# A change to a kernel

A Trainium2 kernel in raw Bass. Each change is traced through the code before it is run; then its result is given, and at the end why.

## The inputs

From the reference program:

~~~python
kernel_name = 'mk_vit_tower_d1_tok_img1024_r4_3bfeac'
~~~

The reference program's inputs, by name, type and shape:

~~~text
x: float32 [16, 4, 128, 256]
L0_tok_w1: float32 [32, 128]
L0_tok_b1: float32 [32]
L0_tok_w2: float32 [512, 32]
L0_tok_b2: float32 [512]
L0_attn_W_qkv: float32 [768, 256]
L0_attn_b_qkv: float32 [768]
L0_attn_W_o: float32 [256, 256]
L0_attn_b_o: float32 [256]
L0_ffn_gate_w: float32 [64, 256]
L0_ffn_gate_bias: float32 [64]
L0_ffn_eg_w: float32 [64, 128, 256]
L0_ffn_eu_w: float32 [64, 128, 256]
L0_ffn_ed_w: float32 [64, 256, 128]
L0_ffn_sg_w: float32 [256, 256]
L0_ffn_su_w: float32 [256, 256]
L0_ffn_sd_w: float32 [256, 256]
~~~

## The kernel

This version passes the check below. Parts that the changes do not touch are left out, as marked.

~~~python
import concourse.bass as bass
from concourse import mybir
from contextlib import ExitStack
F32 = mybir.dt.float32
BF16 = mybir.dt.bfloat16
I32 = mybir.dt.int32
ALU = mybir.AluOpType
ACT = mybir.ActivationFunctionType
AX = mybir.AxisListType.X
SP, PE, POOL = mybir.EngineType.SP, mybir.EngineType.PE, mybir.EngineType.Pool
SCALAR, VECTOR = mybir.EngineType.Activation, mybir.EngineType.DVE
P = 128
NB = 16
NG = 4
D = 256
KT = D // P
TOKENS = NB * P
HID = 32
HEADS, HD = 16, 16
GH = 4
NGRP = HEADS // GH
E, INTER, TOPK = 64, 128, 6
EG, TOPG = 8, 4
EPS = 1e-5
BIG = 3.0e38
NEG = -1.0e30
REGION = TOKENS + P
SLOTS = E * REGION
ROW = D + 2
W_AT, TO_AT = D, D + 1
NTILES = (TOKENS * TOPK - E) // P + E
U = 12
TURNS = -(-NTILES // U)
FULL = TOKENS * TOPK // P // U
NT = TURNS * U
NTAB = NT + 2
RING = 8
NY = 4
NFIN = 6
NROW = 4
TAIL_AHEAD = 2
DEAD = 20
NOWHERE = 1 << 30
WCOLS = KT * 2 * INTER + D
_at = 0
C_AT = {}
for _name, _n in (("ident", P), ("causal", P), ("before", P), ("half", 2), ("ebase", E),
                  ("dest", NB * TOPK), ("spill", 1 + NY), ("upto", E), ("tile", NTAB)):
    C_AT[_name] = (_at, _n)
    _at += _n
C_COLS = _at
def wait(eng, sem, n):
    if not isinstance(n, int) or n > 0:
        eng.wait_ge(sem, n)
def build(nc, x, w1t, b1, w2t, b2, wqkv, bqkv, wo, bo, gate, gbias, sgu, sd, wexp, const, out):
    ds = bass.ds
    slots_dram = nc.dram_tensor("slot_rows", (SLOTS + DEAD * P, ROW), F32, kind="Internal").ap()
    y_dram = nc.dram_tensor("y_rows", (TOKENS * TOPK + NY * P, D), F32, kind="Internal").ap()
    with ExitStack() as ctx:
        def sb(name, shape, dt=F32):
            return ctx.enter_context(nc.sbuf_tensor(name, shape, dt))
        def psum(name):
            return ctx.enter_context(nc.psum_tensor(name, [P, 512], F32))
        def sem(name):
            return ctx.enter_context(nc.semaphore(name))
        const_sb = sb("const_sb", [P, C_COLS])
        def c(name, rows=P):
            at, n = C_AT[name]
            return const_sb[0:rows, at:at + n]
        ident = c("ident")
        ident_b = sb("ident_b", [P, P], BF16)
        causal_b = sb("causal_b", [P, GH, P], BF16)
        before_b = sb("before_b", [P, P], BF16)
        ones_b = sb("ones_b", [P, P], BF16)
        upto_b = sb("upto_b", [E, E], BF16)
        w1_sb = sb("w1_sb", [P, HID])
        b1_sb = sb("b1_sb", [HID, 1])
        w2_sb = sb("w2_sb", [HID, NG, P])
# ... lines 79 to 115 left out
        ont = sb("ont", [P, KT, P])
        row = sb("row", [P, NROW - 2, TOPK, ROW])
        gth = sb("gth", [P, E])
        score = sb("score", [P, E])
        gmx = sb("gmx", [P, EG + TOPG])
        gmx8 = sb("gmx8", [P, 8])
        gmr = sb("gmr", [P, EG + TOPG])
        gsel = sb("gsel", [P, EG])
        masked = sb("masked", [P, 2, E + 2])
        top8 = sb("top8", [P, 8])
        topr = sb("topr", [P, E + 2])
        tsum = sb("tsum", [P, 1])
        tinv = sb("tinv", [P, 2])
        sel_b = sb("sel_b", [P, 2, E], BF16)
        selsum = sb("selsum", [P, E + 1], BF16)
        key0 = sb("key0", [P, E])
        key = sb("key", [P, E])
        key8 = sb("key8", [P, 8])
        wraw = sb("wraw", [P, TOPK])
        wjunk = sb("wjunk", [P, TOPK, E])
        slot_ix = sb("slot_ix", [P, NROW, TOPK], I32)
        cnt_i = sb("cnt_i", [E, 2], I32)
        n_f = sb("n_f", [E, 1])
        n_first = sb("n_first", [1, 1])
        nt_f = sb("nt_f", [E, 4])
        nt_b = sb("nt_b", [E, 1], BF16)
        cum = sb("cum", [E, 1])
        past = sb("past", [E, NTAB])
        tab = sb("tab", [1, 5, NTAB])
        tabf = sb("tabf", [1, NTAB + 1])
        tab_i = sb("tab_i", [1, NTAB, 4], I32)
        rank_i = sb("rank_i", [1, NTAB], I32)
        slot_i = sb("slot_i", [1, NTAB + U], I32)
        live = sb("live", [1, TURNS + 1])
        last_turn = sb("last_turn", [1, 1], I32)
        wring = sb("wring", [P, RING, WCOLS])
        xring = sb("xring", [P, U, ROW])
        y = sb("y", [P, NY, D])
        pads = sb("pads", [P, 1 + NY, ROW])
        early_rows = xring[:].rearrange("p (i k) n -> p i k n", k=TOPK)
        def row_of(img):
            n = img % NROW
            return row[:, n, :, :] if n < NROW - 2 else early_rows[:, n - NROW + 2, :, :]
        spare = wring[:].rearrange("p r n -> p (r n)")
        junk = spare[:, 0:NG * D]
        flat = x_sb[:].rearrange("p b g d -> p (b g d)")
        x2t_all = x_sb[:].rearrange("p b g d -> p (b g) d")
        at = NB * D
        sth = flat[:, at:at + 2 * 2 * D].rearrange("p (m n) -> p m n", m=2)
        at += 2 * 2 * D
        sht = flat[:, at:at + 4 * 2 * D].rearrange("p (t m n) -> p t m n", t=2, m=2)
        at += 4 * 2 * D
        fin_sb = flat[:, at:at + NFIN * TOPK * D].rearrange("p (i k n) -> p i k n", k=TOPK, n=D)
        xt = prob[:, :, 0:KT, :]
        silu, hm, ht = probt[:, :, 0, :], probt[:, :, 1, :], probt[:, :, 2, :]
        ps = [psum(f"ps{i}") for i in range(8)]
        psQ, psO, psA, psX, psC = ps[0:4], ps[4], ps[5], ps[6], ps[7]
        psS, psT = ps[0:2], ps[2:4]
        psG, psU, psD, psL = ps[0:2], ps[2:4], ps[4:6], ps[4:8]
        s = {}
        def S(name):
            if name not in s:
                s[name] = sem(name)
            return s[name]
        weights_in = {name: S(f"{name}_in") for name in ("w1", "b1", "w2", "b2", "wqkv", "bqkv", "wo", "bo", "gbias",
                                                         "gate", "sgu", "sd")}
        const_in = S("const_in")
        x_in = [S(f"x_in{i}") for i in range(7)]
        for name in ("consts_ready", "sum_act", "sum_dve", "tok_chain", "tok_hid", "tok_tanh",
                     "tok_h", "bv_spread", "bv_projected", "bias_joined", "tok_w", "tok_shift", "tok_exp",
                     "mix_chain", "ln1_done", "xn_transposed", "xnt_ready", "qk_done", "q_ready", "k_ready",
                     "qk_bias", "v_done", "v_ready", "scores_done", "nmax_ready", "exp_done",
                     "prob_transposed", "probt_ready", "pv_done", "ot_ready", "ot_turned", "c2_chain", "o_ready",
                     "o_transposed", "ont_ready", "bias_added", "proj_done", "ln_chain", "x2_ready", "var_ready", "root_ready", "var_eps", "half_set",
                     "x2_transposed", "x2t_ready", "gate_done", "gate_tanh", "g_chain", "score_read", "sel_ready",
                     "pos_done", "key_read", "d_chain", "pool_step", "gu_done", "gu_silu", "sh_chain", "counted",
                     "shared_done", "h2_ready", "row_ready", "t_chain", "t_count", "t_cum", "t_past", "t_rows",
                     "tab_ready", "xt_done", "xt_ready",
                     "up_done", "silu_done", "h_ready", "h_turned", "ht_ready", "down_done", "pads_zero", "pads_ready", "y_ready",
                     "fin_half", "fin_pair", "fin_ready"):
            S(name)
        scattered = [S(f"scattered{i}") for i in range(NROW)]
        padded = S("padded")
        w_in = [S(f"w_in{q}") for q in range(U)]
        xt_in = [S(f"xt_in{q}") for q in range(U)]
        y_out = [S(f"y_out{a}") for a in range(NY)]
        stored = S("stored")
        fin_in = [S(f"fin_in{j}") for j in range(NFIN)]
        block = ctx.enter_context(nc.Block())
        def image_loop(eng, step, first, last):
            for b in range(first, last + 1):
                step(b, b % 2)
        PARTS = ((0, 1), (1, 4), (4, 8), (8, 12), (12, NB))
        PART_AT = {0: 2, 3: 3, 7: 4}
        ACT_SUMS = {-3: (0, 1, 2), -1: (4, 5), 0: (8,), 1: (9,), 2: (10, 11), 3: (12,), 4: (13,), 5: (14,), 6: (15,)}
        DVE_SUMS = {-3: (3,), -1: (6, 7)}
        def part_at(part):
            bank, col = ((psA, 0), (psX, 0), (psC, 0), (psC, E), (psC, E))[part]
            n = PARTS[part][1] - PARTS[part][0]
            return bank[0:HID, col:col + n], bank[:, col:col + NG * n]
        TABLES = 4
        MUL_AT = {2: 1, 8: 2, 13: 3}
        def has(b, lo=0, hi=NB - 1):
            return not isinstance(b, int) or lo <= b <= hi
        def tile_loop(eng, engine, step, first, drain):
            for t in range(first, 0):
                step(0, t, t, False)
            for i in range(FULL):
                for q in range(U):
                    step(i, q, U * i + q, False)
            last = eng.value_load(last_turn[0:1, 0:1], min_val=FULL - 1, max_val=TURNS - 1)
            with eng.Fori(FULL, TURNS) as i:
                with eng.If(i < last + 1):
                    for q in range(U):
                        step(i, q, U * i + q, False)
            for q in range(drain):
                step(last + 1, q, U * last + (U + q), True)
            return last
        def loaded(src, engine, most):
            why = "the table's making bounds it for any counts"
            _, vals = nc.values_load_multi_w_load_instructions(src, engines=[engine], min_val=0, max_val=max(most),
                                                               skip_runtime_bounds_check_because=why)
            return [nc.s_assert_within(v, 0, m, skip_runtime_bounds_check_because=why)
                    for v, m in zip(vals, most)]
        @block.sync
        def _(sp):
            def load_image(j):
                sp.dma_start(x_sb[:, j, :, :], x[j].rearrange("g c d -> c g d")).then_inc(x_in[j], 16)
            load_image(0)
            sp.dma_start(w1_sb[:], w1t).then_inc(weights_in["w1"], 16)
            sp.dma_start(b1_sb[:], b1).then_inc(weights_in["b1"], 16)
            sp.dma_start(w2_sb[:], w2t).then_inc(weights_in["w2"], 16)
            sp.dma_start(b2_sb[:], b2).then_inc(weights_in["b2"], 16)
            load_image(1)
            sp.dma_start(const_sb[:], const).then_inc(const_in, 16)
            load_image(2)
            load_image(3)
            sp.dma_start(wqkv_sb[:], wqkv).then_inc(weights_in["wqkv"], 16)
            sp.dma_start(bqkv_sb[:], bqkv).then_inc(weights_in["bqkv"], 16)
            sp.dma_start(wo_sb[:], wo).then_inc(weights_in["wo"], 16)
            sp.dma_start(bo_sb[:], bo.to_broadcast([P, D])).then_inc(weights_in["bo"], 16)
            for j in range(1, 4):
                sp.dma_start(x_sb[:, 4 * j:4 * j + 4, :, :].rearrange("p b g d -> p (b g) d"),
                             x[4 * j:4 * j + 4].rearrange("b g c d -> c (b g) d")).then_inc(x_in[3 + j], 16)
            sp.dma_start(gbias_sb[:], gbias.to_broadcast([P, E])).then_inc(weights_in["gbias"], 16)
            sp.dma_start(gate_sb[:], gate).then_inc(weights_in["gate"], 16)
            sp.dma_start(sgu_sb[:], sgu).then_inc(weights_in["sgu"], 16)
            sp.dma_start(sd_sb[:], sd).then_inc(weights_in["sd"], 16)
            sp.wait_ge(S("pads_ready"), 1)
            sp.dma_start(slots_dram[0:SLOTS, :].rearrange("(e r) n -> r e n", e=E)[0:P],
                         pads[:, 0:1, :].to_broadcast([P, E, ROW])).then_inc(padded, 16)
            for k in range(0, DEAD, NY):
                sp.dma_start(slots_dram[SLOTS + k * P:SLOTS + (k + NY) * P, :].rearrange("(a r) n -> r a n", a=NY),
                             pads[:, 1:1 + NY, :]).then_inc(padded, 16)
            sp.wait_ge(padded, 16 + 16 * (DEAD // NY))
            for n in range(NROW):
                sp.wait_ge(scattered[n], 16 * TOPK * NB // NROW)
            sp.wait_ge(S("tab_ready"), TABLES)
            def load_tile(i, q, t, tail):
                u, uq = t + 1, (q + 1) % U
                at, slot, ex, fresh = loaded(tab_i[0:1, ds(u, 1), :].rearrange("p a b -> p (a b)"), SP,
                                             (SLOTS + (DEAD - 1) * P, RING - 1, E - 1, 1))
                wait(sp, S("down_done"), u - RING + 1)
                sp.dma_start(wring[:, ds(slot, 1), :], wexp[ds(ex, 1)].rearrange("a p d -> p a d"),
                             cond=fresh).then_inc(w_in[uq], 16)
                wait(sp, y_out[uq % NY], 16 * (U // NY * (i + (q + 1) // U - 1) + uq // NY + 1))
                sp.dma_start(xring[:, uq, :], slots_dram[ds(at, P), :]).then_inc(xt_in[uq], 16)
            last = tile_loop(sp, SP, load_tile, -1, 0)
            sp.wait_ge(xt_in[0], 16 * last + 32)
            sp.wait_ge(w_in[0], 16 * last + 32)
            for a in range(NY):
                sp.wait_ge(y_out[a], 16 * (U // NY) * last + 16 * (U // NY))
            for b in range(NB):
                wait(sp, S("fin_ready"), b - NFIN + 1)
                sp.dma_start(fin_sb[:, b % NFIN, :, :].rearrange("p k d -> p (k d)"),
                             y_dram[b * P * TOPK:(b + 1) * P * TOPK, :].rearrange(
                                 "(p k) d -> p (k d)", k=TOPK)).then_inc(fin_in[b % NFIN], 16)
        @block.gpsimd
        def _(pool):
            pool.wait_ge(const_in, 16)
            nc.gpsimd.memset(pads[:], 0.0).then_inc(S("pads_zero"), 1)
            pool.wait_ge(S("pads_zero"), 1)
            nc.gpsimd.tensor_copy(pads[:, :, TO_AT:TO_AT + 1].rearrange("p a o -> p (a o)").bitcast(I32),
                                  c("spill").bitcast(I32)).then_inc(S("pads_ready"), 1)
            def roots(lo, hi, n):
                nc.gpsimd.tensor_scalar(rv[:, lo:hi], mv[:, lo:hi, 1], EPS, None, ALU.add).then_inc(S("var_eps"), 1)
                pool.wait_ge(S("var_eps"), n)
                nc.gpsimd.tensor_tensor(rs[:, lo:hi], rv[:, lo:hi], minus_half[:, lo:hi], ALU.pow).then_inc(
                    S("root_ready"), 1)
            nc.gpsimd.memset(minus_half[:], -0.5).then_inc(S("half_set"), 1)
            pool.wait_ge(S("half_set"), 1)
            for n in range(2):
                pool.wait_ge(S("var_ready"), n + 1)
                roots(n, n + 1, n + 1)
            pool.wait_ge(S("bias_joined"), 1)
            def step(b, par):
                v, e = b + 1, b - 3
                def scatter(choices):
                    for k in choices:
                        nc.gpsimd.indirect_dma_start(
                            out=slots_dram,
                            out_offset=bass.IndirectOffsetOnAxis(ap=slot_ix[:, e % NROW, k:k + 1], axis=0),
                            in_=row_of(e)[:, k, :], in_offset=None).then_inc(scattered[e % NROW], 16)
                if has(v):
                    pool.wait_ge(S("ln1_done"), v + 1)
                    nc.gpsimd.tensor_tensor(h_all[:, v, :], h_all[:, v, :], bo_sb[:], ALU.add).then_inc(
                        S("bias_added"), 1)
                ahead = TAIL_AHEAD if b == NB else 0
                if ahead:
                    pool.wait_ge(S("row_ready"), e + 1)
                    scatter(range(ahead))
                if -2 < b <= NB:
                    pool.wait_ge(S("var_ready"), b + 4 if b < 0 else 2 * b + 4 if b <= 12 else b + 16)
                    roots(0 if has(b + 3) else 1, 2 if has(b - 1) else 1, b + 4)
                if has(e):
                    pool.wait_ge(S("row_ready"), e + 1)
                    pool.sem_inc(S("pool_step"), 1)
                    scatter(range(ahead, TOPK))
            image_loop(pool, step, -2, NB + 2)
            pool.wait_ge(S("tab_ready"), TABLES)
            def scatter_tile(i, q, t, tail):
                a = q % NY
                turn = U // NY * i + q // NY
                pool.wait_ge(S("y_ready"), t + 1)
                wait(pool, y_out[a], 16 * turn)
                pool.sem_inc(S("pool_step"), 1)
                nc.gpsimd.indirect_dma_start(
                    out=y_dram,
                    out_offset=bass.IndirectOffsetOnAxis(ap=xring[:, q, TO_AT:TO_AT + 1].bitcast(I32), axis=0),
                    in_=y[:, a, :], in_offset=None, bounds_check=TOKENS * TOPK + NY * P - 1,
                    oob_is_err=False).then_inc(y_out[a], 16)
            tile_loop(pool, POOL, scatter_tile, 0, 0)
        @block.scalar
        def _(act):
            summed = [0]
            def sum_image(b):
                act.wait_ge(x_in[min(b, 3 + b // 4)], 16)
                if summed[0]:
                    act.wait_ge(S("sum_act"), summed[0])
                summed[0] += 1
                nc.scalar.activation(junk, x_sb[:, b, :, :].rearrange("p g d -> p (g d)"), ACT.Identity,
                                     accum_out=xsum[:, b:b + 1]).then_inc(S("sum_act"), 1)
            def mixing_tanh(part):
                lo, hi = PARTS[part]
                act.wait_ge(S("tok_hid"), 2 * part + 1)
                nc.scalar.activation(gel[:, 3, lo:hi], gel[:, 2, lo:hi], ACT.Tanh, scale=0.7978845608028654).then_inc(
                    S("tok_tanh"), 1)
            def mixing_exp(part):
                lo, hi = PARTS[part]
                act.wait_ge(S("tok_shift"), part + 1)
                nc.scalar.activation(wexpd[:, lo:hi, :], wshift[:, lo:hi, :], ACT.Exp).then_inc(S("tok_exp"), 1)
            sum_image(0)
            mixing_tanh(0)
            sum_image(1)
            mixing_exp(0)
            sum_image(2)
            def shared_silu(j):
                for m in range(2):
                    act.wait_ge(S("gu_done"), 4 * j + m + 1)
                    wait(act, S("sh_chain"), 2 * (j - 1) + m + 1)
                    nc.scalar.activation(sth[:, m, :], psG[m][:], ACT.Silu).then_inc(S("gu_silu"), 1)
            def step(b, par):
                a, v, cc, d, q = b + 2, b + 1, b - 1, b - 2, 1 - par
                if b == 1:
                    mixing_exp(2)
                def exp(img, g):
                    n, sp = NGRP * img + g, g % 2
                    act.wait_ge(S("nmax_ready"), n + 1)
                    wait(act, S("prob_transposed"), n - 1)
                    for j in range(GH):
                        last = nc.scalar.activation(prob[:, sp, j, :], psQ[g][:, j * P:(j + 1) * P], ACT.Exp,
                                                    bias=nmax[:, g, j:j + 1])
                    last.then_inc(S("exp_done"), 1)
                def turn(g):
                    n, sp = NGRP * b + g, g % 2
                    act.wait_ge(S("prob_transposed"), n + 1)
                    wait(act, S("pv_done"), n - 1)
                    nc.scalar.copy(probt[:, sp].rearrange("p a k -> p (a k)"), psQ[g][:]).then_inc(
                        S("probt_ready"), 1)
                def keys(m):
                    for half in range(2):
                        last = nc.scalar.activation(kpair[:, par, m, half, :], psA[:, (2 + m) * P:(3 + m) * P],
                                                    ACT.Identity, bias=bk_half[:, m, half:half + 1],
                                                    scale=c("half")[:, half:half + 1])
                    last.then_inc(S("k_ready"), 1)
                def queries(m):
                    nc.scalar.activation(qt[:, par, m, :], psA[:, m * P:(m + 1) * P], ACT.Identity,
                                         bias=bq_small[:, m:m + 1], scale=HD ** -0.5).then_inc(S("q_ready"), 1)
# ... lines 404 to 414 left out
                for img in ACT_SUMS.get(b, ()):
                    sum_image(img)
                if b > 1 and b - 1 in PART_AT:
                    mixing_exp(PART_AT[b - 1])
                if has(d):
# ... lines 420 to 456 left out
                if b in PART_AT:
                    mixing_tanh(PART_AT[b])
                if isinstance(b, int) and b == NB + 1:
                    shared_silu(0)
            image_loop(act, step, -2, NB + 1)
            act.wait_ge(S("tab_ready"), TABLES)
            nc.scalar.activation(silu[:, 0, :], silu[:, 1, :], ACT.Silu)
            def tile_step(i, q, t, tail):
                u = t + 1
                if not tail:
                    act.wait_ge(S("xt_done"), u + 1)
                    wait(act, S("up_done"), u - 1)
                    nc.scalar.copy(xt[:, (q + 1) % 2].rearrange("p a k -> p (a k)"),
                                   psT[(q + 1) % 2][:, 0:D]).then_inc(S("xt_ready"), 1)
                if has(t, 0, NT) and not tail:
                    act.wait_ge(S("up_done"), t + 1)
                    wait(act, S("h_ready"), t - 1)
                    nc.scalar.activation(silu[:, q % 2, :], psS[q % 2][:, 0:INTER], ACT.Silu).then_inc(
                        S("silu_done"), 1)
                if has(t - 1, 0, NT):
                    act.wait_ge(S("h_turned"), t)
                    wait(act, S("down_done"), t - 2)
                    nc.scalar.copy(ht[:, (q + 1) % 2, :], ps[4 + (q + 1) % 2][:, 0:P]).then_inc(S("ht_ready"), 1)
            tile_loop(act, SCALAR, tile_step, -1, 1)
            for j in range(1, 4):
                shared_silu(j)
# ... lines 483 to 487 left out
        def _(dve):
            tok = [0]
            def link(ins, chain, base, count):
                count[0] += 1
                ins.then_inc(S(chain), 1)
                dve.wait_ge(S(chain), base + count[0])
            def start(chain):
                dve.sem_clear(S(chain))
                return [0]
            nc.vector.memset(ones_b[:], 1.0)
            nc.vector.memset(selsum[:, 0:E], 0.0)
            nc.vector.memset(selsum[:, E:E + 1], float(DEAD - NY))
            nc.vector.memset(gmx[:, EG:], BIG)
            nc.vector.memset(masked[:, :, E:], BIG)
# ... lines 502 to 506 left out
            def sum_image(b):
                dve.wait_ge(x_in[min(b, 3 + b // 4)], 16)
                nc.vector.reduce_sum(xsum[:, b:b + 1], x_sb[:, b, :, :].rearrange("p g d -> p (g d)"),
                                     axis=AX).then_inc(S("sum_dve"), 1)
            def lk(ins):
                link(ins, "tok_chain", 0, tok)
            def hidden(part):
                lo, hi = PARTS[part]
                at = part_at(part)[0]
                dve.wait_ge(weights_in["b1"], 16)
                dve.wait_ge(S("tok_h"), part + 1)
                g = [gel[:, k, lo:hi] for k in range(5)]
                lk(nc.vector.tensor_scalar(g[0], at, 1.0 / D, b1_sb[:, 0:1], ALU.mult, ALU.add))
                lk(nc.vector.tensor_tensor(g[1], g[0], g[0], ALU.mult))
                lk(nc.vector.tensor_scalar(g[1], g[1], 0.044715, 1.0, ALU.mult, ALU.add))
                nc.vector.tensor_tensor(g[2], g[0], g[1], ALU.mult).then_inc(S("tok_hid"), 1)
            def constants():
                dve.wait_ge(const_in, 16)
                nc.vector.tensor_copy(ident_b[:], ident)
                for k in range(GH):
                    nc.vector.tensor_copy(causal_b[:, k, :], c("causal"))
                nc.vector.tensor_copy(before_b[:], c("before"))
                nc.vector.tensor_copy(upto_b[:], c("upto", E)).then_inc(S("consts_ready"), 1)
            def gelu(part):
                lo, hi = PARTS[part]
                g = [gel[:, k, lo:hi] for k in range(5)]
                dve.wait_ge(S("tok_tanh"), part + 1)
                nc.vector.scalar_tensor_tensor(out=g[4], in0=g[3], scalar=1.0, in1=g[0],
                                               op0=ALU.add, op1=ALU.mult).then_inc(S("tok_hid"), 1)
            def shift(part):
# ... lines 537 to 540 left out
                lk(nc.vector.scalar_tensor_tensor(
                    out=wtok[:, lo:hi, :], in0=at.rearrange("p (g b) -> p b g", g=NG), scalar=0.5,
                    in1=b2_sb[:].unsqueeze(1).to_broadcast([P, n, NG]), op0=ALU.mult, op1=ALU.add))
                lk(nc.vector.tensor_reduce(wsm[:, 0, lo:hi], wtok[:, lo:hi, :], axis=AX, op=ALU.max))
                nc.vector.tensor_tensor(wshift[:, lo:hi, :], wtok[:, lo:hi, :],
                                        wsm[:, 0, lo:hi].unsqueeze(2).to_broadcast([P, n, NG]),
                                        ALU.subtract).then_inc(S("tok_shift"), 1)
            def weights(part):
                lo, hi = PARTS[part]
                n = hi - lo
                dve.wait_ge(S("tok_exp"), part + 1)
                lk(nc.vector.tensor_reduce(wsm[:, 1, lo:hi], wexpd[:, lo:hi, :], axis=AX, op=ALU.add))
                lk(nc.vector.reciprocal(wsm[:, 2, lo:hi], wsm[:, 1, lo:hi]))
                lk(nc.vector.tensor_tensor(wtok[:, lo:hi, :], wexpd[:, lo:hi, :],
                                           wsm[:, 2, lo:hi].unsqueeze(2).to_broadcast([P, n, NG]), ALU.mult))
# ... lines 556 to 560 left out
            def image(t, img):
                return t[:, ds(img, 1), :].rearrange("p a d -> p (a d)")
            def mix(a, g):
                hb = image(h_all, a)
                xg = x_sb[:, ds(a, 1), g, :].rearrange("p a d -> p (a d)")
                wg = wtok[:, ds(a, 1), g:g + 1].rearrange("p a d -> p (a d)")
                if g == 0:
                    dve.sem_clear(S("mix_chain"))
                    nc.vector.tensor_scalar(hb, xg, wg, None, ALU.mult).then_inc(S("mix_chain"), 1)
                    return
                dve.wait_ge(S("mix_chain"), g)
                nc.vector.scalar_tensor_tensor(out=hb, in0=xg, scalar=wg, in1=hb, op0=ALU.mult,
                                               op1=ALU.add).then_inc(S("mix_chain"), 1)
            def apply(src, dst, which):
                return nc.vector.tensor_scalar(dst, src, mv[:, which, 0:1], rs[:, which:which + 1],
                                               ALU.subtract, ALU.mult)
            def nmax_of(b, g):
                dve.wait_ge(S("scores_done"), NGRP * b + g + 1)
                nc.vector.tensor_reduce(nmax[:, g, :], psQ[g][:].rearrange("p (a k) -> p a k", a=GH), axis=AX,
                                        op=ALU.max, negate=True).then_inc(S("nmax_ready"), 1)
            o3 = psX[:].rearrange("p (h d) -> p h d", d=2 * HD)
            def den_of(cc):
                dve.wait_ge(S("ot_turned"), cc + 1)
                nc.vector.reciprocal(rden[:], o3[:, :, HD:HD + 1].rearrange("p h o -> p (h o)")).then_inc(
                    S("c2_chain"), 1)
            def normalise(cc):
                dve.wait_ge(S("c2_chain"), cc + 1)
                wait(dve, S("o_transposed"), cc)
                nc.vector.tensor_tensor(o_sb[:].rearrange("p (h d) -> p h d", d=HD), o3[:, :, 0:HD],
                                        rden[:].unsqueeze(2).to_broadcast([P, HEADS, HD]), ALU.mult).then_inc(
                    S("o_ready"), 1)
            ROUTE = 12
            def route(d, q, k):
# ... lines 594 to 599 left out
                if k == 1:
                    dve.wait_ge(S("score_read"), d + 1)
                else:
                    dve.wait_ge(S("g_chain"), k - 1)
                mk = masked[:, q, :]
                def done(ins):
                    ins.then_inc(S("g_chain"), 1)
                if k == 1:
                    done(nc.vector.tensor_reduce(gmx[:, 0:EG], score[:].rearrange("p (g e) -> p g e", g=EG),
                                                 axis=AX, op=ALU.max))
                elif k == 2:
                    done(nc.vector.max(gmx8[:], gmx[:]))
# ... lines 612 to 623 left out
                elif k == 8:
                    nc.vector.tensor_scalar(sel_b[:, q, :], topr[:, 0:E], -BIG, None, ALU.is_equal).then_inc(
                        S("sel_ready"), 1)
                    done(nc.vector.reduce_sum(tsum[:], top8[:, 2:8], axis=AX))
                elif k == 9:
                    done(nc.vector.tensor_scalar(tsum[:], tsum[:], 1e-8, None, ALU.add))
                elif k == 10:
                    done(nc.vector.reciprocal(tinv[:, q:q + 1], tsum[:]))
                elif k == 11:
                    at = C_AT["dest"][0]
                    done(nc.vector.tensor_copy(
                        row_of(d)[:, :, TO_AT:TO_AT + 1].rearrange("p k o -> p (k o)").bitcast(I32),
                        const_sb[:, ds(at + TOPK * d, TOPK)].bitcast(I32)))
                elif k == ROUTE:
                    pass
            def place(d, q, k):
# ... lines 640 to 651 left out
                elif k == 3:
                    dve.wait_ge(S("d_chain"), 2)
                    nc.vector.tensor_scalar(slot_ix[:, d % NROW, :], key8[:, 0:TOPK], 1.0, None, ALU.subtract)
                elif k == 4:
                    nc.vector.tensor_tensor(wjunk[:], key[:].unsqueeze(1).to_broadcast([P, TOPK, E]),
                                            key8[:, 0:TOPK].unsqueeze(2).to_broadcast([P, TOPK, E]),
                                            ALU.is_equal).then_inc(S("d_chain"), 1)
                elif k == 5:
                    dve.wait_ge(S("d_chain"), 3)
                    nc.vector.tensor_tensor(wjunk[:], wjunk[:], masked[:, q, 0:E].unsqueeze(1).to_broadcast([P, TOPK, E]),
                                            ALU.mult).then_inc(S("d_chain"), 1)
                elif k == 6:
                    dve.wait_ge(S("d_chain"), 4)
                    nc.vector.reduce_sum(wraw[:], wjunk[:], axis=AX).then_inc(S("d_chain"), 1)
                elif k == 7:
                    dve.wait_ge(S("d_chain"), 5)
                    nc.vector.tensor_scalar(row_of(d)[:, :, W_AT:W_AT + 1].rearrange("p k o -> p (k o)"), wraw[:],
                                            tinv[:, q:q + 1], None, ALU.mult).then_inc(S("row_ready"), 1)
            def shared_mul(j):
                for m in range(2):
                    dve.wait_ge(S("gu_silu"), 2 * j + m + 1)
                    dve.wait_ge(S("gu_done"), 4 * j + 3 + m)
                    wait(dve, S("shared_done"), 4 * (j - 1))
                    nc.vector.tensor_tensor(sht[:, j % 2, m, :], sth[:, m, :], psU[m][:], ALU.mult).then_inc(
                        S("sh_chain"), 1)
            def shared_out(j):
                for n in range(4):
                    hb = h_all[:, 4 * j + n, :]
                    dve.wait_ge(S("shared_done"), 4 * j + n + 1)
                    nc.vector.tensor_tensor(hb, hb, psD[n % 2][:, 0:D], ALU.add).then_inc(S("h2_ready"), 1)
            def step(b, par):
# ... lines 683 to 717 left out
                if b == 0:
                    hidden(2)
                lo, hi = 0 if has(a) else 1, 2 if has(cc) else 1
                ln = [0]
                def norm_step(ins):
                    ins.then_inc(S("ln_chain"), 1)
                    ln[0] += 1
# ... lines 725 to 761 left out
                if has(cc):
                    dve.wait_ge(S("root_ready"), b + 4)
                    wait(dve, scattered[cc % NROW], 16 * TOPK * (cc // NROW))
                    apply(image(h_all, cc).unsqueeze(1).to_broadcast([P, TOPK, D]), row_of(cc)[:, :, 0:D], 1).then_inc(S("x2_ready"), 1)
                if b in PART_AT:
                    gelu(PART_AT[b])
                if b > 1 and b - 1 in PART_AT:
                    weights(PART_AT[b - 1])
            def first_norm(n):
                mix(n, 0)
                for g in range(1, NG):
                    mix(n, g)
                dve.wait_ge(S("mix_chain"), NG)
                nc.vector.bn_stats(st[:, n, :], image(h_all, n)).then_inc(S("ln_chain"), 1)
                dve.wait_ge(S("ln_chain"), n + 1)
                nc.vector.bn_aggr(mv[:, n, :], st[:, n, :]).then_inc(S("var_ready"), 1)
            def first_apply(n):
                dve.wait_ge(S("root_ready"), n + 1)
                apply(image(h_all, n), xn[:, n, :], n).then_inc(S("ln1_done"), 1)
# ... lines 781 to 801 left out
            def lt(ins):
                link(ins, "t_chain", 0, tn)
# ... lines 804 to 811 left out
            nc.vector.tensor_copy(nt_b[:], nt_f[:, 1:2]).then_inc(S("t_rows"), 1)
            dve.wait_ge(S("t_cum"), 1)
            lt(nc.vector.tensor_copy(cum[:], psX[0:E, 0:1]))
            nc.vector.tensor_scalar(past[:], c("tile", E), cum[:, 0:1], None, ALU.is_ge).then_inc(S("t_rows"), 1)
            dve.wait_ge(S("t_past"), 1)
            ex, before, rank = (psX[0:1, k * NTAB:(k + 1) * NTAB] for k in range(3))
            lt(nc.vector.tensor_tensor(tab[:, 1, :], c("tile", 1), before, ALU.subtract))
            lt(nc.vector.tensor_scalar(tab[:, 1, :], tab[:, 1, :], float(P), None, ALU.mult))
            lt(nc.vector.scalar_tensor_tensor(out=tab[:, 4, :], in0=psC[0:1, 0:NTAB], scalar=n_first[:, 0:1],
                                              in1=tab[:, 1, :], op0=ALU.add, op1=ALU.subtract))
            lt(nc.vector.scalar_tensor_tensor(out=tab[:, 2, :], in0=ex, scalar=float(REGION), in1=tab[:, 4, :],
                                              op0=ALU.mult, op1=ALU.add))
            lt(nc.vector.tensor_scalar(tab[:, 3, :], tab[:, 2, :], float(SLOTS + (DEAD - 1) * P), None, ALU.min))
            nc.vector.tensor_copy(tab_i[:, :, 0], tab[:, 3, :]).then_inc(S("tab_ready"), 1)
            nc.vector.tensor_scalar(tab_i[:, :, 2], ex, float(E - 1), None, ALU.min).then_inc(S("tab_ready"), 1)
            lt(nc.vector.tensor_copy(rank_i[:], rank))
            lt(nc.vector.tensor_copy(tabf[:, 1:NTAB + 1], rank))
            nc.vector.tensor_single_scalar(tab_i[:, :, 1], rank_i[:], RING - 1, ALU.bitwise_and)
            lt(nc.vector.tensor_single_scalar(slot_i[:, 2:NTAB + 2], rank_i[:], RING - 1, ALU.bitwise_and))
            nc.vector.tensor_tensor(tab_i[:, :, 3], tabf[:, 1:NTAB + 1], tabf[:, 0:NTAB],
                                    ALU.not_equal).then_inc(S("tab_ready"), 1)
            lt(nc.vector.tensor_scalar(live[:], psX[0:1, 0:NTAB:U][:, 0:TURNS + 1], float(E), None, ALU.is_lt))
            lt(nc.vector.reduce_sum(live[:, 0:1], live[:, 0:TURNS], axis=AX))
            nc.vector.tensor_scalar(last_turn[:], live[:, 0:1], -1.0, None, ALU.add).then_inc(S("tab_ready"), 1)
            dve.wait_ge(S("tab_ready"), TABLES)
            shared_mul(0)
            shared_out(0)
            def tile_step(i, q, t, tail):
                if not tail:
                    dve.wait_ge(xt_in[q], 16 * i + 16)
                    dve.wait_ge(S("silu_done"), t + 1)
                    wait(dve, S("h_turned"), t - 1)
                    nc.vector.tensor_tensor(hm[:, q % 2, :], silu[:, q % 2, :], psS[q % 2][:, INTER:2 * INTER],
                                            ALU.mult).then_inc(S("h_ready"), 1)
                v, a = t - 2, (q - 2) % NY
                if has(v, 0, NT):
                    dve.wait_ge(S("down_done"), t - 1)
                    turn = U // NY * i + (q - 2) // NY
                    wait(dve, y_out[a], 16 * turn)
                    nc.vector.tensor_scalar(y[:, a, :], ps[6 + q % 2][:, 0:D],
                                            xring[:, (q - 2) % U, W_AT:W_AT + 1], None,
                                            ALU.mult).then_inc(S("y_ready"), 1)
            tile_loop(dve, VECTOR, tile_step, 0, 2)
            for b in range(NB + 2):
                if b in MUL_AT:
                    shared_mul(MUL_AT[b])
                if b < NB:
                    f = fin_sb[:, b % NFIN, :, :]
                    dve.wait_ge(fin_in[b % NFIN], 16 * (b // NFIN) + 16)
                    nc.vector.tensor_tensor(f[:, 0:3, :], f[:, 0:3, :], f[:, 3:6, :], ALU.add).then_inc(
                        S("fin_half"), 1)
                if b >= 2:
                    f = fin_sb[:, (b - 2) % NFIN, :, :]
                    dve.wait_ge(S("fin_pair"), 2 * (b - 2) + 2)
                    nc.vector.tensor_tensor(h_all[:, b - 2, :], f[:, 0, :], f[:, 2, :], ALU.add).then_inc(
                        S("fin_ready"), 1)
                if 1 <= b <= NB:
                    f = fin_sb[:, (b - 1) % NFIN, :, :]
                    dve.wait_ge(S("fin_half"), b)
                    nc.vector.tensor_tensor(f[:, 0, :], f[:, 0, :], f[:, 1, :], ALU.add).then_inc(S("fin_pair"), 1)
                    if b - 1 < 4:
                        dve.wait_ge(S("h2_ready"), b)
                        rest = h_all[:, b - 1, :]
                    else:
                        dve.wait_ge(S("shared_done"), b)
                        rest = psL[(b - 1) % 4][:, 0:D]
                    nc.vector.tensor_tensor(f[:, 2, :], f[:, 2, :], rest, ALU.add).then_inc(S("fin_pair"), 1)
        @block.tensor
        def _(pe):
            def mm(*a, **k):
                return nc.tensor.matmul(*a, **k)
            def both(dst, lhs, rhs):
                for k in range(KT):
                    last = mm(dst, lhs(k), rhs(k), start=k == 0, stop=k == KT - 1)
                return last
            def mixing_in(part):
                lo, hi = PARTS[part]
                at = part_at(part)[0]
                pe.wait_ge(weights_in["w1"], 16)
                for name, sums in (("sum_act", ACT_SUMS), ("sum_dve", DVE_SUMS)):
                    pe.wait_ge(S(name), sum(img < hi for part_of in sums.values() for img in part_of))
                mm(at, w1_sb[:], xsum[:, lo:hi], start=True, stop=True).then_inc(S("tok_h"), 1)
            def mixing_out(part):
                lo, hi = PARTS[part]
                n, at = hi - lo, part_at(part)[1]
                pe.wait_ge(weights_in["w2"], 16)
                pe.wait_ge(S("tok_hid"), 2 * part + 2)
                for g in range(NG):
                    last = mm(at[:, g * n:(g + 1) * n], w2_sb[:, g, :], gel[:, 4, lo:hi], start=True, stop=True)
                last.then_inc(S("tok_w"), 1)
# ... lines 902 to 905 left out
            def shared_up(j, m):
                pe.wait_ge(S("x2t_ready"), 4 * j + 4)
                x4 = x2t_all[:, 4 * j:4 * j + 4, :]
                both((psG + psU)[m][:], lambda k: sgu_sb[:, k, m * P:(m + 1) * P],
                     lambda k: x4[:, :, k * P:(k + 1) * P]).then_inc(S("gu_done"), 1)
            def shared_down(j):
                pe.wait_ge(S("sh_chain"), 2 * j + 2)
                for n in range(4):
                    wait(pe, S("h2_ready"), 4 * j + n - 1)
                    both(psD[n % 2][:, 0:D], lambda k: sht[:, j % 2, k, n * P:(n + 1) * P],
                         lambda k: sd_sb[:, k, :]).then_inc(S("shared_done"), 1)
            FIRST_CHUNK = {(NB, 2): 0, (NB, 3): 1, (NB + 1, 2): 2, (NB + 2, 1): 3}
            def shared_between(b, k):
                part = FIRST_CHUNK.get((b, k)) if isinstance(b, int) else None
                if part is not None:
                    shared_up(0, part)
            def step(b, par):
# ... lines 923 to 944 left out
                def turn(g):
                    n, sp = NGRP * b + g, g % 2
                    pe.wait_ge(S("exp_done"), n + 1)
                    for j in range(GH):
                        last = nc.tensor.transpose(psQ[g][:, j * P:(j + 1) * P], prob[:, sp, j, :], ident)
                    last.then_inc(S("prob_transposed"), 1)
                def pv(g):
                    n, sp = NGRP * b + g, g % 2
                    pe.wait_ge(S("probt_ready"), n + 1)
                    if g == 0:
                        pe.wait_ge(S("v_ready"), b + 1)
                        wait(pe, S("ot_ready"), b)
                    for j in range(GH):
                        last = mm(psO[32 * j:32 * j + 32, g * P:(g + 1) * P], vaug[:, par, 2 * g + j % 2 + 8 * (j // 2), :],
                                  probt[:, sp, j, :], start=True, stop=True)
                    last.then_inc(S("pv_done"), 1)
                def two(dst, src, done):
                    for k in range(KT):
                        last = nc.tensor.transpose(dst[:, k * P:(k + 1) * P], src[:, k * P:(k + 1) * P], ident)
                    last.then_inc(S(done), 1)
                def project():
                    for m in (2, 3, 0, 1):
                        last = both(psA[:, m * P:(m + 1) * P], lambda k: wqkv_sb[:, k, m * P:(m + 1) * P],
                                    lambda k: xnt[:, par, k, :])
                    last.then_inc(S("qk_done"), 1)
# ... lines 970 to 1000 left out
                if has(cc):
                    pe.wait_ge(S("o_ready"), cc + 1)
                    wait(pe, S("key_read"), e + 1)
                    if has(e) and b in PART_AT:
                        pe.wait_ge(S("tok_hid"), 2 * PART_AT[b] + 1)
                    if has(e) and b - 1 in PART_AT:
                        pe.wait_ge(S("tok_shift"), PART_AT[b - 1] + 1)
                    two(psC, o_sb, "o_transposed")
# ... lines 1009 to 1042 left out
                if b == -2:
                    pe.wait_ge(S("bv_spread"), 1)
                    pe.wait_ge(weights_in["wo"], 16)
                    both(psC[:, 0:D], lambda k: bv_wide[:, k, :], lambda k: wo_sb[:, k, :]).then_inc(
                        S("bv_projected"), 1)
                if b == 0:
                    mixing_out(2)
            image_loop(pe, step, -2, NB + 2)
            pe.wait_ge(S("counted"), NB)
            pe.wait_ge(S("key_read"), NB)
            mm(psX[0:E, 0:1], selsum[:, 0:E], ones_b[:, 0:1], start=True, stop=True)
            mm(psX[0:E, 1:2], selsum[:, 1:E + 1], ones_b[:, 0:1], start=True, stop=True)
            mm(psX[0:1, E:2 * E], ones_b[:, 0:1], selsum[:, 0:E], start=True, stop=True).then_inc(S("t_count"), 1)
            pe.wait_ge(S("t_rows"), 1)
            mm(psX[0:E, 0:1], upto_b[:], nt_b[:], start=True, stop=True).then_inc(S("t_cum"), 1)
            pe.wait_ge(S("t_rows"), 2)
            for k in range(3):
                mm(psX[0:1, k * NTAB:(k + 1) * NTAB], nt_f[:, k:k + 1], past[:], start=True, stop=True)
            mm(psC[0:1, 0:NTAB], nt_f[:, 3:4], past[:], start=True, stop=True).then_inc(S("t_past"), 1)
            shared_down(0)
            pe.wait_ge(S("tab_ready"), TABLES)
            pe.wait_ge(S("h2_ready"), 4)
            slots = {}
            def tile_step(i, q, t, tail):
                u = t + 1
                if not tail:
                    uq = (q + 1) % U
                    pe.wait_ge(xt_in[uq], 16 * (i + (q + 1) // U) + 16)
                    wait(pe, S("xt_ready"), u - 1)
                    for k in range(KT):
                        last = nc.tensor.transpose(psT[uq % 2][:, k * P:(k + 1) * P],
                                                   xring[:, uq, k * P:(k + 1) * P], ident)
                    last.then_inc(S("xt_done"), 1)
                def slot_of(first, n):
                    row_at = slot_i[0:1, ds(first + 2, n)]
                    return loaded(row_at, PE, (RING - 1,) * n)
                if q <= 0:
                    slots.clear()
                    if q == 0:
                        slots.update(zip((-2, -1, 0), slot_of(t - 2, 3)))
                if has(t, 0, NT) and not tail:
                    pe.wait_ge(S("xt_ready"), t + 1)
                    pe.wait_ge(w_in[q], 16 * i + 16)
                    wait(pe, S("h_ready"), t - 1)
                    both(psS[q % 2][:, 0:2 * INTER], lambda k: xt[:, q % 2, k, :],
                         lambda k: wring[:, ds(slots[q], 1), k * 2 * INTER:(k + 1) * 2 * INTER]).then_inc(
                        S("up_done"), 1)
                    if q + 1 < U:
                        slots[q + 1], = slot_of(t + 1, 1)
                v = t - 1
                if has(v, 0, NT) and not (tail and q):
                    vq = (q - 1) % 2
                    pe.wait_ge(S("h_ready"), v + 1)
                    wait(pe, S("ht_ready"), v - 1)
                    nc.tensor.transpose(ps[4 + vq][:, 0:P], hm[:, vq, :], ident).then_inc(S("h_turned"), 1)
                v = t - 2
                if has(v, 0, NT):
                    vq = q % 2
                    pe.wait_ge(S("ht_ready"), v + 1)
                    wait(pe, S("y_ready"), v - 1)
                    mm(ps[6 + vq][:, 0:D], ht[:, vq, :], wring[:, ds(slots[q - 2], 1), KT * 2 * INTER:WCOLS],
                       start=True, stop=True).then_inc(S("down_done"), 1)
            last = tile_loop(pe, PE, tile_step, -1, 2)
            pe.wait_ge(S("y_ready"), U * last + U)
            pe.wait_ge(S("xt_ready"), U * last + (U + 1))
            def late_up(j, m):
                if j > 1:
                    if m < 2:
                        pe.wait_ge(S("gu_silu"), 2 * (j - 1) + m + 1)
                    else:
                        pe.wait_ge(S("sh_chain"), 2 * (j - 1) + m - 1)
                both((psG + psU)[m][:], lambda k: sgu_sb[:, k, m * P:(m + 1) * P],
                     lambda k: x2t_all[:, 4 * j:4 * j + 4, k * P:(k + 1) * P]).then_inc(S("gu_done"), 1)
            def late_down(j):
                pe.wait_ge(S("sh_chain"), 2 * j + 2)
                for n in range(4):
                    b = 4 * j + n
                    if b >= 8:
                        pe.wait_ge(S("fin_pair"), 2 * (b - 4) + 2)
                    mm(psL[b % 4][:, 0:D], ident, h_all[:, b, :], start=True, stop=False)
                    for k in range(KT):
                        last = mm(psL[b % 4][:, 0:D], sht[:, j % 2, k, n * P:(n + 1) * P], sd_sb[:, k, :],
                                  start=False, stop=k == KT - 1)
                    last.then_inc(S("shared_done"), 1)
# ... lines 1127 to 1136 left out
_ARGS = ("x", "w1t", "b1", "w2t", "b2", "wqkv", "bqkv", "wo", "bo", "gate", "gbias", "sgu", "sd", "wexp",
         "const")
def kernel(x, L0_tok_w1, L0_tok_b1, L0_tok_w2, L0_tok_b2, L0_attn_W_qkv, L0_attn_b_qkv, L0_attn_W_o, L0_attn_b_o,
# ... lines 1140 to 1144 left out
    def rows(w):
        w = np.asarray(w)
        return np.ascontiguousarray(w.T.reshape(KT, P, w.shape[0]).transpose(1, 0, 2))
    const = np.zeros((P, C_COLS), np.float32)
    def put(name, v):
        at, n = C_AT[name]
        const[:, at:at + n] = v
# ... lines 1152 to 1156 left out
    put("ebase", np.arange(E)[None, :] * REGION + P + 1)
    at = (np.arange(NB)[None, :, None] * P + p[:, None, None]) * TOPK + np.arange(TOPK)
    spill = np.full((P, 1 + NY), NOWHERE, np.int32)
    spill[:, 1:] = TOKENS * TOPK + np.arange(NY)[None, :] * P + p[:, None]
    put("spill", spill.view(np.float32))
    put("dest", at.astype(np.int32).reshape(P, NB * TOPK).view(np.float32))
    put("upto", p[:, None] <= np.arange(E)[None, :])
    put("tile", np.arange(NTAB)[None, :])
# ... lines 1165 to 1182 left out
    aps = [nc.dram_tensor(n, arrays[n].shape, mybir.dt.from_np(arrays[n].dtype), kind="ExternalInput").ap()
           for n in _ARGS]
    out = nc.dram_tensor("out", (TOKENS, D), F32, kind="ExternalOutput").ap()
# ... lines 1186 to 1189 left out
~~~

## The check

Each version is built for the chip and then run in the instruction-level simulator with its race detector on. The run must end, and the outputs must be finite and agree with the reference within bounds. A version can fail by a data race, a semaphore race, a deadlock, NaN or inf, wrong values, a read of memory that it has not written, or a refusal by the build. The simulator fills memory that was never written with NaN and refuses most reads of bytes that still belong to an earlier tile.

## Change 1, to the kernel above

~~~diff
--- before.py
+++ after.py
@@ -29,17 +29,17 @@
 ROW = D + 2
 W_AT, TO_AT = D, D + 1
 NTILES = (TOKENS * TOPK - E) // P + E
-U = 12
+U = 6
 TURNS = -(-NTILES // U)
 FULL = TOKENS * TOPK // P // U
 NT = TURNS * U
 NTAB = NT + 2
 RING = 8
-NY = 4
+NY = 6
 NFIN = 6
 NROW = 4
 TAIL_AHEAD = 2
-DEAD = 20
+DEAD = 12
 NOWHERE = 1 << 30
 WCOLS = KT * 2 * INTER + D
 _at = 0
@@ -149,7 +149,8 @@
         live = sb("live", [1, TURNS + 1])
         last_turn = sb("last_turn", [1, 1], I32)
         wring = sb("wring", [P, RING, WCOLS])
-        xring = sb("xring", [P, U, ROW])
+        xring = sb("xring", [P, 2 * TOPK, ROW])
+        place_of = sb("place_of", [P, U, 2], I32)
         y = sb("y", [P, NY, D])
         pads = sb("pads", [P, 1 + NY, ROW])
         early_rows = xring[:].rearrange("p (i k) n -> p i k n", k=TOPK)
@@ -190,7 +191,7 @@
                      "x2_transposed", "x2t_ready", "gate_done", "gate_tanh", "g_chain", "score_read", "sel_ready",
                      "pos_done", "key_read", "d_chain", "pool_step", "gu_done", "gu_silu", "sh_chain", "counted",
                      "shared_done", "h2_ready", "row_ready", "t_chain", "t_count", "t_cum", "t_past", "t_rows",
-                     "tab_ready", "xt_done", "xt_ready",
+                     "tab_ready", "row_read", "xt_done", "xt_ready",
                      "up_done", "silu_done", "h_ready", "h_turned", "ht_ready", "down_done", "pads_zero", "pads_ready", "y_ready",
                      "fin_half", "fin_pair", "fin_ready"):
             S(name)
@@ -275,14 +276,11 @@
                 u, uq = t + 1, (q + 1) % U
                 at, slot, ex, fresh = loaded(tab_i[0:1, ds(u, 1), :].rearrange("p a b -> p (a b)"), SP,
                                              (SLOTS + (DEAD - 1) * P, RING - 1, E - 1, 1))
-                wait(sp, S("down_done"), u - RING + 1)
+                wait(sp, S("row_read"), u - U + 1)
                 sp.dma_start(wring[:, ds(slot, 1), :], wexp[ds(ex, 1)].rearrange("a p d -> p a d"),
                              cond=fresh).then_inc(w_in[uq], 16)
-                wait(sp, y_out[uq % NY], 16 * (U // NY * (i + (q + 1) // U - 1) + uq // NY + 1))
                 sp.dma_start(xring[:, uq, :], slots_dram[ds(at, P), :]).then_inc(xt_in[uq], 16)
             last = tile_loop(sp, SP, load_tile, -1, 0)
-            sp.wait_ge(xt_in[0], 16 * last + 32)
-            sp.wait_ge(w_in[0], 16 * last + 32)
             for a in range(NY):
                 sp.wait_ge(y_out[a], 16 * (U // NY) * last + 16 * (U // NY))
             for b in range(NB):
@@ -341,10 +339,12 @@
                 pool.sem_inc(S("pool_step"), 1)
                 nc.gpsimd.indirect_dma_start(
                     out=y_dram,
-                    out_offset=bass.IndirectOffsetOnAxis(ap=xring[:, q, TO_AT:TO_AT + 1].bitcast(I32), axis=0),
+                    out_offset=bass.IndirectOffsetOnAxis(ap=place_of[:, q, 1:2], axis=0),
                     in_=y[:, a, :], in_offset=None, bounds_check=TOKENS * TOPK + NY * P - 1,
                     oob_is_err=False).then_inc(y_out[a], 16)
-            tile_loop(pool, POOL, scatter_tile, 0, 0)
+            last = tile_loop(pool, POOL, scatter_tile, 0, 0)
+            pool.wait_ge(xt_in[0], 16 * last + 32)
+            pool.wait_ge(w_in[0], 16 * last + 32)
         @block.scalar
         def _(act):
             summed = [0]
@@ -849,8 +849,12 @@
                     turn = U // NY * i + (q - 2) // NY
                     wait(dve, y_out[a], 16 * turn)
                     nc.vector.tensor_scalar(y[:, a, :], ps[6 + q % 2][:, 0:D],
-                                            xring[:, (q - 2) % U, W_AT:W_AT + 1], None,
+                                            place_of[:, (q - 2) % U, 0:1].bitcast(F32), None,
                                             ALU.mult).then_inc(S("y_ready"), 1)
+                if not tail:
+                    wait(dve, y_out[q % NY], 16 * (U // NY * i + q // NY))
+                    nc.vector.tensor_copy(place_of[:, q, :], xring[:, q, W_AT:TO_AT + 1].bitcast(I32)).then_inc(
+                        S("row_read"), 1)
             tile_loop(dve, VECTOR, tile_step, 0, 2)
             for b in range(NB + 2):
                 if b in MUL_AT:
@@ -1076,10 +1080,10 @@
                 def slot_of(first, n):
                     row_at = slot_i[0:1, ds(first + 2, n)]
                     return loaded(row_at, PE, (RING - 1,) * n)
-                if q <= 0:
+                if q == 0:
+                    known = {k - U: slots[k] for k in (U - 2, U - 1, U) if k in slots}
                     slots.clear()
-                    if q == 0:
-                        slots.update(zip((-2, -1, 0), slot_of(t - 2, 3)))
+                    slots.update(known if len(known) == 3 else zip((-2, -1, 0), slot_of(t - 2, 3)))
                 if has(t, 0, NT) and not tail:
                     pe.wait_ge(S("xt_ready"), t + 1)
                     pe.wait_ge(w_in[q], 16 * i + 16)
@@ -1087,7 +1091,7 @@
                     both(psS[q % 2][:, 0:2 * INTER], lambda k: xt[:, q % 2, k, :],
                          lambda k: wring[:, ds(slots[q], 1), k * 2 * INTER:(k + 1) * 2 * INTER]).then_inc(
                         S("up_done"), 1)
-                    if q + 1 < U:
+                    if q + 1 < U or isinstance(i, int) and i + 1 < FULL:
                         slots[q + 1], = slot_of(t + 1, 1)
                 v = t - 1
                 if has(v, 0, NT) and not (tail and q):
~~~

### Trace

1. The hunks in order.
   - Constants: U 12→6, NY 4→6, DEAD 20→12. TURNS, FULL, NT, NTAB and the spill columns follow.
   - `xring` becomes `[P, 2*TOPK, ROW]`, which is still 12 slots. `place_of` [P,6,2] I32 is new.
   - Semaphore `row_read` is new.
   - `load_tile`: `down_done` becomes `row_read`, and the `y_out` wait goes. Two closing waits leave SP.
   - Pool takes its offsets from `place_of` and gains those closing waits.
   - DVE takes the weight from `place_of` and gains a copy that increments `row_read`.
   - PE: slot numbers carry over between turns.

2. Constants. NTILES = 12224//128 + 64 = 159, TURNS = 27, FULL = 16, NT = 162, NTAB = 164. The three table products take 492 of 512 fp32 columns, so they stay in one bank. `psX[0:1, 0:NTAB:U]` gives columns 0, 6, ..., 162, which is 28 = TURNS+1. The largest `last` is 26, so the load-ahead tile is 162, inside the table. SBUF growth is `y` 2048 B plus `pads` 2064 B plus `place_of` 48 B, less about 300 B of tables. The total cannot be formed because allocations at lines 79 to 115 are left out.

3. Dead tiles. `selsum[:, E]` is 6, so the dead region's count is 768. A tile walks down from it: SLOTS + 768 − 128·j. At most 5 dead tiles finish the last turn and one is loaded ahead, so j is 0..5 and the blocks are 6..1, all below 12. Padding DMAs run for k = 0 and 6, and the wait is 16 + 16·2 = 48, which matches. Spill destinations 6..2 modulo 6 are distinct, and `y_dram` and `bounds_check` both grow with NY. Closed.

4. Does `wait(sp, S("row_read"), u - U + 1)` still protect `wring`? A fresh load for tile u overwrites rank r−8, whose last tile is at most u−8. The wait proves the copy of tile u−6. In that DVE step, `dve.wait_ge(S("down_done"), t - 1)` came first with t−1 = u−7, so tiles 0..u−8 have finished their down matmuls. For u = 8 this is the copy of tile 2 behind `down_done` 1. For u ≤ 7 no slot has been used twice. It is exactly enough.

5. Does it protect `xring`? Slot u%6 last held tile u−6. Its readers are the PE transpose and the DVE copy. The copy follows `silu_done` t+1, which follows up, `xt_ready` and `xt_done`. Pool no longer reads `xring`, so the removed `y_out` wait has no reader left there. Early row scatters from `xring` are covered by SP's `scattered` waits. `xt_in[uq]` and `w_in[uq]` never carry two loads in flight, since DVE waited for the former and PE's up for the latter before that copy.

6. `place_of` reuse. Copy t waits `y_out[q] >= 16*i`, that is, the scatter of tile t−6, which itself followed `y_ready` for it. Both readers of the old pair have ended. `y` turn counts: with U//NY = 1, q = 0 gives turn i−1 for tile t−2, and q = 2 gives i. The final SP waits of 16·last + 16 on six semaphores are right. Pool's closing waits of 16·last + 32 count the ahead load correctly.

7. Does the I32 copy damage the weight? The Trainium skill on VectorE says integers are exact only below 2^24 on the fp32 path. If the copy converted, a weight's bits near 2^30 would lose about six low bits, a relative error near 4e-6. Indices below 2^24 and the power of two NOWHERE stay exact. The values hold either way. The copy stays in SBUF and its element starts are aligned.

8. Is copy t ordered before `y` of tile t reads its scalar on the same engine? In steady state, PE in step t+2 waits `h_ready` t+2, which is `hm` of t+1, issued after copy t. Then comes `down_done` t+1, which the reader awaits. That orders it by semaphore.

9. The tail. For the last tile T, DVE issues `hm` T, `y` T−2, copy T, then in the drain `y` T−1 and `y` T. PE's down of T awaits `hm` T and `y_ready` T−1, both before copy T, so no semaphore covers copy T → `y` T. What stands between is `y` T−1, one whole DVE instruction. The Trainium skill on VectorE measured a scalar operand stale only for consecutive operations and states that one intervening DVE op removes it. The values are therefore right. Whether the race detector asks for more is not shown. The code's own DVE chains usually do wait, as with `fin_pair` across one intervening instruction, so this place stays open.

10. Pool's read of `place_of` follows `y_ready` t+1, incremented by a later instruction of the FIFO DVE that itself read the pair. Closed apart from step 9.

11. PE slots. At q = 0, i = 0, `known` is empty and three values are loaded. At q = 5 of turns 0..14 key 6 is added, and the next turn maps 4, 5, 6 to −2, −1, 0. Turn 15 adds no key 6, so the dynamic body finds two and reloads from t−2. The drain does the same, with indices at most 164, inside the written columns of `slot_i`. Down at q = 0 and 1 uses −2 and −1. At t = −1 nothing reads `slots`.

12. Cycles. Load u needs copy u−6, which needs down of u−8 and the scatter of u−12. PE needs load t+1 in step t, so needs copy t−5. All lie in the past, so no cycle forms.

13. Weighing. Counts, slots and addresses agree. The riskiest access is the drain's read of `place_of` for the last tile, closed for values by the intervening `y` of tile T−1 but by no semaphore. The forecast is a pass, with a data race there as the main alternative and the unsummed SBUF space a lesser one.

Verdict before the run: it passes the check (chance of passing: 60 in 100).

### Result

The version failed with a data race.

~~~text
RaceCondition: Single-core race (core 0)
READ(place_of) without proper synchronization with prior op WRITE(place_of) which is DVE instruction #1075, but this READ is only synchronized with DVE instructions through #1074.
Prior Instruction I-9105 : DVE TensorCopy wait:S[y_out5]>=R[DVE_tmp_9028] out=[dt.int32@place_of_set+10:[[12, 128], [1, 2]]] in=[dt.int32@xring_set+1546:[[3096, 128], [1, 2]]]  update:S[row_read]++1
Current Instruction I-9123 : DVE TensorScalarPtr wait:S[y_out5]>=R[DVE_tmp_9115] out=[dt.float32@y_set+1280:[[1536, 128], [1, 256]]] in=[dt.float32@ps7_set:[[512, 128], [1, 256]], dt.float32@place_of_set+10:[[12, 128], [1, 1]]] op0=AluOpType.mult reverse0=False op1=AluOpType.bypass reverse1=False apply_transpose=False is_tensor_scalar_addr=False is_scalar_tensor_tensor=False is_tensor_tensor_scan=False negate_second_output=False  update:S[y_ready]++1
~~~

## Trying a fix

Step 9 found it. `place_of_set+10` and `y_set+1280` are slot 5: WRITE I-9105 (DVE #1075) is the copy of last tile T, READ I-9123 its drain `tensor_scalar`, synchronized only through #1074. The reader needs `row_read` at t - 1; an intervening instruction is no semaphore.

~~~diff
--- before.py
+++ after.py
@@ -847,4 +847,5 @@
                 if has(v, 0, NT):
                     dve.wait_ge(S("down_done"), t - 1)
+                    dve.wait_ge(S("row_read"), t - 1)
                     turn = U // NY * i + (q - 2) // NY
                     wait(dve, y_out[a], 16 * turn)
~~~

Copy n raises `row_read` to n + 1, so scaling tile t - 2 needs count t - 1. In the drain's two steps these are T and T + 1, both already issued, so no deadlock follows. A later copy's increment comes from the same in-order engine, as with `fin_half`. The wait also serves Pool through `y_ready`. A second fault that the first hid, perhaps around the moved closing waits, is the remaining risk. Chance of passing: 86 in 100.

The patched version passed the check.

The run confirms that the `row_read` wait orders the drain's read; the patched version was not run on a chip. The patch cures the race that the message reports and takes nothing back from the change. In earlier steps `down_done` t − 1 already implies the same order. The printed code shows no other place to mend. The moved closing waits passed only with the rest, so no run proves them alone.

## Why change 1 failed

The rule that decides comes from the message: DVE program order alone does not synchronize a read with a prior write. In steady state PE's transpose waits for `hm` of T+1, which follows copy T, but `not (tail and q)` removes that step in the drain. Before the change, the reader took the weight from `xring`, a DMA's write, behind `dve.wait_ge(xt_in[q], 16 * i + 16)`.

On a chip, `y` of T−1 stands between the two. The Trainium skill's VectorE page measured that one intervening DVE op removes such staleness, so by that measurement only the checker objects (not run).

The trace in hindsight. Step 9 reached the exact pair, then relied on the page's measurement and left the detector's demand open. Step 13 nevertheless ranked a pass first.

That measurement concerns values on silicon. The check also fails on any race that nothing orders. The code hinted at the stricter rule: in the final DVE loop the add to `f[:, 2, :]` and its reader `nc.vector.tensor_tensor(h_all[:, b - 2, :], ...)` have the `fin_half` add between them in the middle trips, yet `dve.wait_ge(S("fin_pair"), 2 * (b - 2) + 2)` is still there. Step 9 noticed this and did not let it decide.

Step 10 has one false phrase: the DVE reader did not read the whole pair, since it takes column 0 while Pool takes `place_of[:, q, 1:2]`. Its ordering does not need that phrase: Pool waits for the `y_ready` increment of `y` T, a DVE instruction after copy T, and a wait on a later DVE instruction is also what orders copy and reader in the steady state. In the patched version `y` T itself follows the `row_read` wait.

To carry over. When a change adds a DVE instruction whose result a later DVE instruction reads, trace a semaphore path to the reader from the writer, or from a DVE instruction after it, and do so in the loop's drain separately, because steps skipped there can remove the ordering that the steady state gets through another engine.
